# A change to a kernel

A Trainium2 kernel in raw Bass. Each change is traced through the code before it is run; then its result is given, and at the end why.

## The inputs

The reference program's inputs, by name, type and shape:

~~~text
x: float32 [4, 512, 256]
ctx_1024: float32 [4, 512, 256]
g_xattn: float32 [2]
g_ffn: float32 [2]
L0_xattn_Wq: float32 [256, 256]
L0_xattn_bq: float32 [256]
L0_xattn_Wk: float32 [256, 256]
L0_xattn_bk: float32 [256]
L0_xattn_Wv: float32 [256, 256]
L0_xattn_bv: float32 [256]
L0_xattn_Wo: float32 [256, 256]
L0_xattn_bo: float32 [256]
L0_ffn_router_w: float32 [8, 256]
L0_ffn_router_b: float32 [8]
L0_ffn_expert_weights: float32 [8, 256, 256]
L1_xattn_Wq: float32 [256, 256]
L1_xattn_bq: float32 [256]
L1_xattn_Wk: float32 [256, 256]
L1_xattn_bk: float32 [256]
L1_xattn_Wv: float32 [256, 256]
L1_xattn_bv: float32 [256]
L1_xattn_Wo: float32 [256, 256]
L1_xattn_bo: float32 [256]
L1_ffn_w1: float32 [1024, 256]
L1_ffn_w2: float32 [256, 1024]
~~~

## The kernel

This version passes the check below. Parts that the changes do not touch are left out, as marked.

~~~python
from contextlib import ExitStack
import concourse.bass as bass
from concourse import mybir
F32 = mybir.dt.float32
F32R = mybir.dt.float32r
BF16 = mybir.dt.bfloat16
U32 = mybir.dt.uint32
ALU = mybir.AluOpType
ACT = mybir.ActivationFunctionType
AX = mybir.AxisListType
RADD = bass.bass_isa.ReduceOp.add
P = 128
B, S, D = 4, 512, 256
H, DH = 16, 16
L = 2
NP = L * B
NT = S // P
NC = D // P
NE = 8
HID = 4 * D
GH = 4
NG = H // GH
# ... lines 23 to 25 left out
HALF = 64
LEAD = 6
RING = 2
LN_EPS = 1e-5
MOE_EPS = 1e-10
# ... lines 31 to 37 stand in the diff
    def __call__(self, kind, mult=1, add=0):
        return mult * self.n.get(kind, 0) + add
    def piece(self):
        return sum(self.n.get(k, 0) for k in XKINDS)
# ... lines 42 to 49 left out
def work_table():
    at = {}
    def put(p, s, *items):
# ... lines 53 to 129 stand in the diff
        p, u = G // H, G % H
        w = G + LEAD
        if 0 <= w < NP * H:
            out.append(("S", (w, half)))
        if 0 <= G < NP * H:
# ... lines 135 to 148 left out
        out += work.get(slot, [])
    return out
def walk(ops, n):
    ops.get("INIT", lambda: None)()
    for kind, args in table():
# ... lines 154 to 159 stand in the diff
            return ctx.enter_context(nc.sbuf_tensor(name, shape, dt))
        def ps(name, shape, dt=F32):
            return ctx.enter_context(nc.psum_tensor(name, shape, dt))
        def sem(name):
            return ctx.enter_context(nc.semaphore(name))
        kd = nc.dram_tensor("kd", [NP, NC, P, SLOTS, S], F32, kind="Internal").ap()
        qd = nc.dram_tensor("qd", [NP, NC, P, SLOTS, S], F32, kind="Internal").ap()
        wq = [sb(f"wq{l}", [P, NC, D]) for l in range(L)]
        wk = [sb(f"wk{l}", [P, NC, D]) for l in range(L)]
        wv = [sb(f"wv{l}", [P, NC, D]) for l in range(L)]
        wo = [sb(f"wo{l}", [P, NC, D]) for l in range(L)]
        bqc = sb("bqc", [P, L, NC])
        bkc = sb("bkc", [P, L, NC])
        bvb = sb("bvb", [P, L, D])
        bob = sb("bob", [P, L, D])
        rwt = sb("rwt", [P, NC, NE])
        rbb = sb("rbb", [P, NE])
        moe = sb("moe", [P, NC, NE * D])
        w1q = sb("w1q", [P, NC, HID], BF16)
# ... lines 179 to 183 left out
        wmean = sb("wmean", [P, 2])
        wth = sb("wth", [P, 4])
# ... lines 186 to 191 stand in the diff
        ks = sb("ks", [P, H // 2, S], F32R)
        vg = sb("vg", [P, 2, NT, H, 32])
        pt = sb("pt", [P, RING, GH, S])
# ... lines 195 to 199 left out
        on = sb("on", [P, NT, D])
        ont = sb("ont", [P, NC, S])
        xs = sb("xs", [P, B, NT, D])
        xn = sb("xn", [P, NT, D])
# ... lines 204 to 210 stand in the diff
        rt = sb("rt", [P, 5, NT, NE])
        re = sb("re", [P, NT, 2, NE])
        rsm = sb("rsm", [P, 8, NT])
        ridx = sb("ridx", [P, NT, 8], U32)
# ... lines 215 to 220 stand in the diff
        xi = sb("xi", [P, NT, D], BF16)
        xit = sb("xit", [P, NC, S], BF16)
        am = sb("am", [P, 6, NT])
        psS = ps("psS", [P, 2, S])
        psT = ps("psT", [P, 2, S])
        psO = ps("psO", [P, S])
        psA = ps("psA", [P, S])
        psX = ps("psX", [P, 2, S])
        c_k = [sem(f"c_k{l}") for l in range(L)]
        c_q = [sem(f"c_q{l}") for l in range(L)]
        c_v = [sem(f"c_v{l}") for l in range(L)]
        c_o = sem("c_o")
        c_gates = sem("c_gates")
        c_bo = sem("c_bo")
        c_rt = sem("c_rt")
        c_moe = sem("c_moe")
        c_raw = sem("c_raw")
        c_pool = sem("c_pool")
        c_tanh = sem("c_tanh")
        d_ctx = [sem(f"d_ctx{r}") for r in range(2)]
        d_x = [sem(f"d_x{b}") for b in range(B)]
# ... lines 242 to 253 left out
        pe_xt = sem("pe_xt")
# ... lines 255 to 258 left out
        pe_xb = sem("pe_xb")
        pe_f1 = sem("pe_f1")
        pe_ht = sem("pe_ht")
        pe_f2 = sem("pe_f2")
        a_exp = sem("a_exp")
# ... lines 264 to 267 left out
        a_ot = sem("a_ot")
        a_rexp = sem("a_rexp")
# ... lines 270 to 275 stand in the diff
        v_quant = sem("v_quant")
        v_max = sem("v_max")
        v_norm = sem("v_norm")
        v_vv = sem("v_vv")
        v_st = sem("v_st")
        v_op = sem("v_op")
        v_rt = sem("v_rt")
        v_me = sem("v_me")
        v_xq = sem("v_xq")
# ... lines 285 to 307 stand in the diff
            return d.rearrange("(c p) o -> p c o", p=P)
        def tokens(a, b):
            return a[b].rearrange("(t p) d -> p t d", p=P)
        block = ctx.enter_context(nc.Block())
        @block.sync
        def _(sp):
            n = Count()
            due = Due()
            def load(dst, src, sm):
                sp.dma_start(dst, src).then_inc(sm, 16)
            def init():
                load(xs[:, 0], tokens(x, 0), d_x[0])
                load(wk[0][:], weight(Wk[0]), c_k[0])
# ... lines 321 to 330 stand in the diff
                if due(pe_split, n("SPLIT")):
                    sp.wait_ge(pe_split, n("SPLIT"))
                load(ctxb[:, p % 2], weight(ctxT[p % B]), d_ctx[p % 2])
            def split(what, p, c):
                i = n("SPLIT")
                at, pr = (kd if what == "K" else qd)[p], parts[:, i % 2]
# ... lines 337 to 344 left out
            def reload(p, g):
                c, r0 = g // 2, g % 2 * GH * DH
# ... lines 347 to 358 left out
            def max_rows(g):
# ... lines 360 to 362 left out
                for k in range(MP):
                    for half in range(2):
                        row, src = HALF * half + KR + k, k * GH * NT + half * 2 * NT
                        sp.dma_start(qs[row:row + 1, 2 * g:2 * g + 2, :].bitcast(F32)
                                     .rearrange("p h (t q) -> p (h t) q", q=P),
                                     mt[src:src + 2 * NT, i % 2, :]).then_inc(d_m[i % 2], 16)
            def xout(b, t):
# ... lines 370 to 376 stand in the diff
        def _(pool):
            n = Count()
# ... lines 379 to 446 stand in the diff
                p1, p2 = (mp[:, i % 2, k * w:(k + 1) * w] for k in range(MP))
                top = mx[:, i % 2].rearrange("p a b -> p (a b)")
# ... lines 449 to 452 left out
                g.tensor_copy(p1.bitcast(F32R), top).then_inc(p_m, 1)
                if due(p_m, 2 * i + 1):
                    pool.wait_ge(p_m, 2 * i + 1)
                g.tensor_tensor(p2.bitcast(F32R), top, p1, ALU.subtract).then_inc(p_m, 1)
            def abs_all():
# ... lines 458 to 486 stand in the diff
            due = Due()
# ... lines 488 to 494 stand in the diff
                if last[b]:
                    if due(*last[b]):
                        pe.wait_ge(*last[b])
                sm, mult, add = freed[kind]
                last[b] = (sm, n(kind, mult, add))
                return psX[:, b, :]
            def init():
                if due(c_pool, POOL_ID):
                    pe.wait_ge(c_pool, POOL_ID)
            def split(what, p, c):
                l = p // B
                o = bank("SPLIT")
                if what == "Q":
                    if due(c_q[l], 32):
                        pe.wait_ge(c_q[l], 32)
                    if due(a_xt, n("XT")):
                        pe.wait_ge(a_xt, n("XT"))
                    w, src = wq[l], xnt
# ... lines 513 to 520 stand in the diff
                i.then_inc(pe_split, 1)
            def vv(p, half):
                l = p // B
                o = bank("VV")
                if due(c_v[l], 32):
                    pe.wait_ge(c_v[l], 32)
                if due(d_ctx[p % 2], 16 * (p // 2 + 1)):
                    pe.wait_ge(d_ctx[p % 2], 16 * (p // 2 + 1))
                for t in range(2):
                    for k in range(NC):
                        i = mm(o[:, t * D:(t + 1) * D], ctxb[:, p % 2, k, (2 * half + t) * P:(2 * half + t + 1) * P],
                               wv[l][:, k, :], start=k == 0, stop=k == NC - 1)
# ... lines 533 to 540 stand in the diff
            def s_pair(w, half):
                g, a, k = w // GH % NG, w % GH // 2, 2 * (w % 2) + half
                if w % GH == 0 and half == 0:
# ... lines 544 to 549 left out
                for r in range(2):
                    at = HALF * r
# ... lines 552 to 554 left out
            def t_pair(G, half):
                g, k, no = G // GH % NG, G % GH, G // GH
                if k == 0 and half == 0:
                    if due(d_m[no % 2], 64 * (no // 2 + 1)):
# ... lines 559 to 564 stand in the diff
                           qs[at:at + KR + MP, 2 * g + half, :], start=True, stop=True)
                i.then_inc(pe_t, 1)
            def pv_quad(s):
                p, g, k = s // H, s // GH % NG, s % GH
                if due(a_exp, 2 * (s + 1)):
                    pe.wait_ge(a_exp, 2 * (s + 1))
# ... lines 571 to 629 left out
            def experts(b, t, e2):
                o = bank("ME")
                if due(c_moe, 32):
                    pe.wait_ge(c_moe, 32)
                for k in range(NC):
# ... lines 635 to 666 stand in the diff
            def f2(b, t):
                o = bank("F2")
                if due(a_ht, n("F2") + 1):
                    pe.wait_ge(a_ht, n("F2") + 1)
# ... lines 671 to 677 left out
        def _(act):
# ... lines 679 to 681 left out
            def bank():
                return psX[:, n.piece() % 2, :]
            def load(dst, src, sm):
                act.dma_start(dst, src).then_inc(sm, 16)
            def init():
# ... lines 687 to 710 stand in the diff
            def split(what, p, c):
                o = bank()
                i, l = n("SPLIT"), p // B
                bias = (bkc if what == "K" else bqc)[:, l, c:c + 1]
                if due(pe_split, i + 1):
                    act.wait_ge(pe_split, i + 1)
                if due((c_k if what == "K" else c_q)[l], 32):
                    act.wait_ge((c_k if what == "K" else c_q)[l], 32)
                if due(p_split, i - 1):
                    act.wait_ge(p_split, i - 1)
                if due(d_p[i % 2], 32 * (i // 2)):
# ... lines 722 to 727 stand in the diff
                    act.wait_ge(pe_xt, n("XT") + 1)
                if due(pe_split, n("SPLIT")):
                    act.wait_ge(pe_split, n("SPLIT"))
                if due(pe_me, n("ME")):
                    act.wait_ge(pe_me, n("ME"))
                if due(pe_rt, n("RT")):
                    act.wait_ge(pe_rt, n("RT"))
                a(xnt[:, c, :], o, ACT.Copy).then_inc(a_xt, 1)
# ... lines 736 to 755 left out
            def mt_(g):
# ... lines 757 to 761 left out
                a(mt[:, i % 2, :].bitcast(F32R), psA[0:MP * GH * NT, 0:P], ACT.Copy).then_inc(a_mt, 1)
            def router():
# ... lines 764 to 785 stand in the diff
                if due(pe_ht, i + 1):
                    act.wait_ge(pe_ht, i + 1)
                if due(pe_f2, i - 1):
# ... lines 789 to 795 stand in the diff
            due = Due()
# ... lines 797 to 803 stand in the diff
                    dve.wait_ge(c_bo, 32)
                for l in range(L):
                    v.tensor_scalar(bob[:, l, :], bob[:, l, :], gt[:, l:l + 1], None, ALU.mult).then_inc(v_bob, 1)
            def stats(b, t):
                i = n("ST")
                r = i // NT % 2
                if due(d_x[b], 16):
                    dve.wait_ge(d_x[b], 16)
                if due(v_op, n("OP")):
                    dve.wait_ge(v_op, n("OP"))
                if due(v_me, n("ME", 2)):
                    dve.wait_ge(v_me, n("ME", 2))
                if due(v_st, 2 * i - 2 * NT):
                    dve.wait_ge(v_st, 2 * i - 2 * NT)
# ... lines 818 to 825 stand in the diff
                l = p // B
                if due(pe_vv, n("VV") + 1):
                    dve.wait_ge(pe_vv, n("VV") + 1)
                if due(c_pool, POOL_VG):
                    dve.wait_ge(c_pool, POOL_VG)
                if due(c_v[l], 32):
                    dve.wait_ge(c_v[l], 32)
# ... lines 833 to 838 left out
            def raw(k):
                return hh[:, 2 * k:2 * k + 2, :].rearrange("p a b -> p (a b)")
            def abs_sum(k):
# ... lines 842 to 844 left out
            def scales():
# ... lines 846 to 939 left out
            def router3():
# ... lines 941 to 978 left out
                if due(v_me, n("ME", 2)):
                    dve.wait_ge(v_me, n("ME", 2))
                v.tensor_tensor(coef[:], re[:, :, 0, :], re[:, :, 1, :], ALU.add).then_inc(v_rt, 1)
            def experts(b, t, e2):
# ... lines 983 to 990 stand in the diff
                    e = 2 * e2 + k
                    if e:
                        if due(v_me, n("ME", 2, k)):
# ... lines 994 to 1027 stand in the diff
                v.tensor_scalar(big, big, Q_EPS, None, ALU.max).then_inc(v_hq, 1)
                if due(v_hq, i + 2):
                    dve.wait_ge(v_hq, i + 2)
                v.tensor_scalar(deq, big, dqf[:, 1:2], None, ALU.mult).then_inc(v_hq, 1)
                v.reciprocal(inv, big).then_inc(v_hq, 1)
                if due(v_hq, i + 4):
                    dve.wait_ge(v_hq, i + 4)
                v.tensor_scalar(inv, inv, 127.0, None, ALU.mult).then_inc(v_hq, 1)
            def f2(b, t):
# ... lines 1037 to 1049 stand in the diff
    import numpy as np
    import concourse.bacc as bacc
    from concourse.bass_utils import run_bass_kernel_spmd
# ... lines 1053 to 1067 left out
    ctxT = arg("ctxT", np.asarray(inputs["ctx_1024"]).transpose(0, 2, 1))
    gx, gf = arg("g_xattn", inputs["g_xattn"]), arg("g_ffn", inputs["g_ffn"])
    wq, bq, wk, bk = both("Wq", True), both("bq", True), both("Wk", True), both("bk", True)
    wv, bv, wo, bo = both("Wv", True), both("bv", False), both("Wo", True), both("bo", False)
    rw = arg("router_w", np.asarray(inputs["L0_ffn_router_w"]).T)
    rb = arg("router_b", inputs["L0_ffn_router_b"])
    ew = arg("experts", np.asarray(inputs["L0_ffn_expert_weights"]).transpose(1, 0, 2).reshape(D, NE * D))
    w1 = arg("w1", np.asarray(inputs["L1_ffn_w1"]).T)
    w2 = arg("w2", np.asarray(inputs["L1_ffn_w2"]).T)
# ... lines 1077 to 1080 left out
~~~

## The check

Each version is built for the chip and then run in the instruction-level simulator with its race detector on. The run must end, and the outputs must be finite and agree with the reference within bounds. A version can fail by a data race, a semaphore race, a deadlock, NaN or inf, wrong values, a read of memory that it has not written, or a refusal by the build. The simulator fills memory that was never written with NaN and refuses most reads of bytes that still belong to an earlier tile. The race detector takes semaphore waits and drains, with what follows from them, as order. Queue order serves between TensorE's matmuls and transposes, except in the row-tile case below; on another engine it does not order a compute instruction's write after an earlier compute instruction's read, whatever the distance. It also counts as data races, when nothing orders them, two engines on one PSUM bank and 32-partition quadrant, reads included; two matmuls from different row tiles of one tiling mode into one bank and quadrant; and two Pool instructions in which different Q7 cores both read or both write the same 16 partitions, the cores being counted from each operand's start partition. A wait on an engine's compute instruction covers its earlier compute instructions. Most reads of SBUF or PSUM bytes last written under another tensor's name are refused, padding included.

## Change 1, to the kernel above

~~~diff
--- before.py
+++ after.py
@@ -31,7 +31,7 @@
 Q_EPS = 1e-5
 MAGIC = 12582912.0
 SCALE = DH ** -0.5
-XKINDS = ("SPLIT", "VV", "XT", "OT", "OP", "RT", "ME", "XB", "F1", "HT", "F2")
+XKINDS = ("SPLIT", "VV", "XT", "OT", "OP", "RT", "ME", "XB", "HT", "F2")
 class Count:
     def __init__(self):
         self.n = {}
@@ -53,77 +53,102 @@
         at.setdefault(2 * H * p + s, []).extend(items)
     def st(p, s, b, *tiles):
         put(p, s, *[("ST", (b, t)) for t in tiles])
+    def pair(p, s, kind, *args, step=1):
+        for c in range(NC):
+            put(p, s + c * step, (kind, (*args, c)))
+    lead = -1
+    put(lead, 20, ("SPLIT", ("K", 0, 1)))
+    put(lead, 21, ("SPLIT", ("Q", 0, 1)))
+    pair(lead, 22, "VV", 0)
+    for t in range(NT):
+        st(lead, 20 + t, 1, t)
+        st(lead, 24 + t, 2, t)
+        st(0, t, 3, t)
+    put(lead, 22, ("LD", ("bo",)), ("BOB", ()))
+    put(lead, 23, ("LN", (1, 0, NT)), ("LD", ("raw",)))
+    put(lead, 24, ("LD", ("k1",)), ("BIAS", (0, 0)))
+    put(lead, 26, ("LN", (2, 0, NT)), ("LD", ("x3",)))
+    put(lead, 26, ("RELOAD", (0, 2)))
+    put(lead, 27, ("RELOAD", (0, 3)), ("BIAS", (1, 0)))
+    pair(lead, 24, "XT")
+    pair(lead, 26, "SPLIT", "Q", 1)
+    pair(lead, 28, "XT")
+    pair(lead, 30, "SPLIT", "Q", 2)
+    pair(0, 0, "SPLIT", "K", 1, step=2)
+    pair(0, 1, "VV", 1, step=2)
+    put(0, 3, ("LN", (3, 0, NT)), ("LD", ("o",)))
+    put(0, 4, ("BIAS", (2, 0)))
+    pair(0, 5, "XT")
+    pair(0, 7, "SPLIT", "Q", 3)
+    put(0, 8, ("LD", ("rt",)), ("BIAS", (3, 0)))
+    pair(0, 10, "SPLIT", "K", 4)
+    put(0, 12, ("CTX", (2,)), ("LD", ("moe",)))
+    pair(0, 13, "SPLIT", "K", 5)
+    put(0, 15, ("CTX", (3,)), ("LD", ("v1",)), ("LD", ("q1",)))
+    pair(0, 17, "SPLIT", "K", 2, step=2)
+    pair(0, 21, "SPLIT", "K", 3, step=2)
+    put(0, 9, ("ABS", (0,)))
+    put(0, 12, ("ABS", (1,)))
+    put(0, 15, ("ABSALL", ()))
+    put(0, 20, ("SCALES", ()))
     for k in range(2):
-        put(-1, 20 + k, ("VV", (0, k)))
-    for t in range(NT):
-        st(-1, 22 + t, 1, t)
-        st(-1, 28 + t, 2, t)
-        st(0, 4 + t, 3, t)
-    put(-1, 25, ("LN", (1, 0)))
-    put(-1, 31, ("LN", (2, 0)))
-    put(0, 8, ("LN", (3, 0)))
-    for p, s, q, b in ((-1, 27, 29, 1), (0, 2, 4, 2), (0, 11, 13, 3)):
-        for c in range(NC):
-            put(p, s + c, ("XT", (c,)))
-            put(p, q + c, ("SPLIT", ("Q", b, c)))
-    put(0, 1, ("SPLIT", ("K", 1, 0)))
-    put(0, 9, ("SPLIT", ("K", 1, 1)))
-    put(0, 6, ("VV", (1, 0)))
-    put(0, 7, ("VV", (1, 1)))
-    for k in range(2):
-        put(0, 16 + 2 * k, ("ABS", (k,)))
         for i in range(2):
-            put(0, 24 + 4 * k + 2 * i, ("QUANT", (k, i)))
-    put(0, 19, ("ABSALL", ()))
-    put(0, 22, ("SCALES", ()))
-    for p in range(1, NP + 1):
+            put(0, 22 + 4 * k + 2 * i, ("QUANT", (k, i)))
+    for p in range(1, NP):
         l, b = (p - 1) // B, (p - 1) % B
         if p < NP - 1:
-            put(p, 1, ("SPLIT", ("K", p + 1, 0)))
             put(p, 2, ("VV", (p + 1, 0)))
-            put(p, 9, ("VV", (p + 1, 1)))
-            put(p, 15 if l == 0 else 13, ("SPLIT", ("K", p + 1, 1)))
-            if p < NP - 2:
+            put(p, 14 if l == 0 else 11, ("VV", (p + 1, 1)))
+            if p + 1 >= B + 2:
+                put(p, 0, ("SPLIT", ("K", p + 1, 0)))
+                put(p, 12, ("SPLIT", ("K", p + 1, 1)))
+            if 2 <= p < NP - 2:
                 put(p, 4, ("CTX", (p + 2,)))
         if 2 <= p <= B + 1:
             st(p, 0, p - 2, NT - 1)
-            put(p, 0, ("LN", (p - 2, 1)))
-            for c in range(NC):
-                put(p, 3 + c, ("XT", (c,)))
-                put(p, 10 + c, ("SPLIT", ("Q", B + p - 2, c)))
-        for c in range(NC):
-            put(p, 5 + c, ("OT", (c,)))
-            put(p, 7 + c, ("OP", (l, b, c)))
-        st(p, 8, b, 0, 1)
-        st(p, 9, b, 2, 3)
-        put(p, 9, ("LN", (b, None)))
+            put(p, 0, ("LN", (p - 2, 0, NT)))
+            pair(p, 3, "XT")
+            pair(p, 9, "SPLIT", "Q", B + p - 2)
+            put(p, 20, ("BIAS", (p - 2, 1)))
+        pair(p, 5, "OT")
+        pair(p, 7, "OP", l, b)
+        st(p, 7, b, 0, 1)
+        st(p, 8, b, 2, 3)
+        put(p, 8, ("LN", (b, 0, NT)))
         if l == 0:
-            put(p, 12, ("XT", (0,)))
-            put(p, 13, ("XT", (1,)))
-            put(p, 14, ("RT", ()), ("R1", ()))
-            put(p, 15, ("R2", ()))
-            put(p, 16, ("R3", ()))
+            pair(p, 11, "XT")
+            put(p, 13, ("RT", ()), ("R1", ()))
+            put(p, 14, ("R2", ()))
+            put(p, 15, ("R3", ()))
             for k in range(NT * NE // 2):
                 put(p, 16 + k, ("ME", (b, k // (NE // 2), k % (NE // 2))))
             for t in range(NT - 1):
                 st(p, 20 + 4 * t, b, t)
         else:
-            put(p, 12, ("XQ", ()))
-            put(p, 15, ("XB", ()))
-            put(p, 16, *[("F1", (t, k)) for t in range(NT) for k in range(HID // S)])
+            put(p, 11, ("XQ", (0, NT)))
+            put(p, 13, ("XB", (0, NT)))
+            put(p, 14, *[("F1", (t,)) for t in range(NT)])
             for t in range(NT):
-                put(p, 17 + 2 * t, ("HQ", (t,)))
-                put(p, 19 + 2 * t, ("HT", (t,)))
-                put(p, 20 + 2 * t, ("F2", (b, t)))
-                put(p, 21 + 2 * t, ("XOUT", (b, t)))
-    put(0, 3, ("CTX", (2,)))
+                put(p, 15 + 3 * t, ("HQ", (t,)))
+                put(p, 17 + 3 * t, ("HT", (t,)))
+                put(p, 18 + 3 * t, ("F2", (b, t)))
+                put(p, 19 + 3 * t, ("XOUT", (b, t)))
+    b = B - 1
+    put(NP, 1, ("GELU", ()))
+    pair(NP, 3, "OT")
+    put(NP, 4, ("OP", (1, b, 0)), ("ST", (b, 0)), ("ST", (b, 1)), ("LN", (b, 0, 2)))
+    put(NP, 4, ("OP", (1, b, 1)), ("ST", (b, 2)), ("ST", (b, 3)), ("LN", (b, 2, 4)))
+    put(NP, 5, ("XQ", (0, 2)), ("XB", (0, 2)), ("XQ", (2, 4)), ("F1", (0,)), ("F1", (1,)), ("XB", (2, 4)))
+    put(NP, 6, ("HQ", (0,)), ("F1", (2,)), ("HQ", (1,)), ("F1", (3,)), ("HT", (0,)), ("HQ", (2,)), ("F2", (b, 0)))
+    put(NP, 7, ("HT", (1,)), ("XOUT", (b, 0)), ("HQ", (3,)), ("F2", (b, 1)), ("XOUT", (b, 1)))
+    for t in (2, 3):
+        put(NP, 8, ("HT", (t,)), ("F2", (b, t)), ("XOUT", (b, t)))
     return at
 def table():
-    out = [("ST", (0, t)) for t in range(NT)] + [("LN", (0, 0))]
-    out += [("SPLIT", ("K", 0, c)) for c in range(NC)]
+    out = [("ST", (0, t)) for t in range(NT)] + [("SPLIT", ("K", 0, 0)), ("LN", (0, 0, NT)), ("LD", ("x1",))]
     out += [("XT", (c,)) for c in range(NC)]
-    out += [("SPLIT", ("Q", 0, c)) for c in range(NC)]
-    out += [("RELOAD", (0, g)) for g in range(NG)]
+    out += [("SPLIT", ("Q", 0, 0)), ("RELOAD", (0, 0)), ("RELOAD", (0, 1))]
+    out += [("LD", ("v0",)), ("LD", ("ctx1",)), ("LD", ("x2",))]
     work = work_table()
     for slot in range(-2 * LEAD, 2 * H * (NP + 1)):
         G, half = slot // 2, slot % 2
@@ -154,6 +179,8 @@
         if kind in ops:
             ops[kind](*args)
         n.n[kind] = n.n.get(kind, 0) + 1
+        if kind in ("LN", "XQ", "XB"):
+            n.n[kind + " tiles"] = n.n.get(kind + " tiles", 0) + args[-1] - args[-2]
 def build(nc, x, ctxT, g_xattn, g_ffn, Wq, bq, Wk, bk, Wv, bv, Wo, bo, rw, rb, ew, w1, w2, out):
     with ExitStack() as ctx:
         def sb(name, shape, dt=F32):
@@ -186,6 +213,7 @@
         dqf = sb("dqf", [P, 2])
         identf = sb("identf", [P, P])
         identb = sb("identb", [P, P], BF16)
+        negm = sb("negm", [P, 1])
         halfs = sb("halfs", [P, NT])
         iota8 = sb("iota8", [P, NE])
         qs = sb("qs", [P, H // 2, S], F32R)
@@ -204,7 +232,7 @@
         xnt = sb("xnt", [P, NC, S])
         st = sb("st", [P, NT, 6])
         mv = sb("mv", [P, 2, NT, 2])
-        lnw = sb("lnw", [P, 4, NT])
+        lnw = sb("lnw", [P, 2, 6, NT])
         ctxb = sb("ctxb", [P, 2, NC, S])
         qf = sb("qf", [P, 2, S])
         parts = sb("parts", [P, 2, 2, S])
@@ -215,6 +243,7 @@
         ridf = sb("ridf", [P, NT, 2])
         rw2 = sb("rw2", [P, NT, 2])
         coef = sb("coef", [P, NT, NE])
+        junk = sb("junk", [P, 1])
         hh = sb("hh", [P, NT, HID])
         hq = sb("hq", [P, 2, HID], BF16)
         hqt = sb("hqt", [P, 2, HID // P, P], BF16)
@@ -270,6 +299,10 @@
         a_xb = sem("a_xb")
         a_f1 = sem("a_f1")
         a_ht = sem("a_ht")
+        a_xn = sem("a_xn")
+        a_xi = sem("a_xi")
+        a_hq = sem("a_hq")
+        a_junk = sem("a_junk")
         v_bob = sem("v_bob")
         v_abs = sem("v_abs")
         v_scale = sem("v_scale")
@@ -285,23 +318,24 @@
         v_hq = sem("v_hq")
         v_f2 = sem("v_f2")
         p_m = sem("p_m")
+        p_ln = sem("p_ln")
         p_split = sem("p_split")
-        p_ln = sem("p_ln")
-        p_xn = sem("p_xn")
         p_xb = sem("p_xb")
         p_sum = sem("p_sum")
         p_xq = sem("p_xq")
         p_hq = sem("p_hq")
         R1_OPS, R2_OPS, R3_OPS = 3, 11, 13
         RT_OPS = R1_OPS + R2_OPS + R3_OPS
-        LN_OPS = 6
+        LN_OPS = 8
         XQ_OPS = 5
         HQ_OPS = 5
-        POOL_KS, POOL_ID, POOL_VG, POOL_ALL = 1, 3, 5, 8
+        POOL_ID, POOL_KS, POOL_HALFS, POOL_VG, POOL_ALL = 2, 3, 5, 6, 9
         split_no = {}
         for kind, args in table():
             if kind == "SPLIT":
                 split_no[args] = len(split_no)
+        def ctx_of(p):
+            return p - B if p in (B, B + 1) else p
         def rows(v, w):
             return v.rearrange("(a n) -> a n", a=1).to_broadcast([P, w])
         def weight(d):
@@ -321,10 +355,37 @@
                 load(bkc[:, 0, :], bk[0], c_k[0])
                 load(wq[0][:], weight(Wq[0]), c_q[0])
                 load(bqc[:, 0, :], bq[0], c_q[0])
-                load(xs[:, 1], tokens(x, 1), d_x[1])
-                load(ctxb[:, 1], weight(ctxT[1]), d_ctx[1])
-                load(xs[:, 2], tokens(x, 2), d_x[2])
-                load(xs[:, 3], tokens(x, 3), d_x[3])
+            def later(what):
+                if what in ("x1", "x2", "x3"):
+                    b = int(what[1])
+                    load(xs[:, b], tokens(x, b), d_x[b])
+                elif what == "ctx1":
+                    load(ctxb[:, 1], weight(ctxT[1]), d_ctx[1])
+                elif what in ("v0", "v1"):
+                    l = int(what[1])
+                    load(wv[l][:], weight(Wv[l]), c_v[l])
+                    load(bvb[:, l, :], rows(bv[l], D), c_v[l])
+                elif what == "k1":
+                    load(wk[1][:], weight(Wk[1]), c_k[1])
+                    load(bkc[:, 1, :], bk[1], c_k[1])
+                elif what == "q1":
+                    load(wq[1][:], weight(Wq[1]), c_q[1])
+                    load(bqc[:, 1, :], bq[1], c_q[1])
+                elif what == "bo":
+                    for l in range(L):
+                        load(bob[:, l, :], rows(bo[l], D), c_bo)
+                elif what == "o":
+                    for l in range(L):
+                        load(wo[l][:], weight(Wo[l]), c_o)
+                elif what == "rt":
+                    load(rwt[:], weight(rw), c_rt)
+                    load(rbb[:], rows(rb, NE), c_rt)
+                elif what == "moe":
+                    for c in range(NC):
+                        load(moe[:, c, :], ew[c * P:(c + 1) * P, :], c_moe)
+                else:
+                    load(hh[:, 0:2, :], weight(w1), c_raw)
+                    load(hh[:, 2:4, :].rearrange("p a (b o) -> p (a b) o", o=D), weight(w2), c_raw)
             def ctx_load(p):
                 if due(pe_vv, n("VV")):
                     sp.wait_ge(pe_vv, n("VV"))
@@ -370,7 +431,8 @@
                 if due(v_f2, n("F2")):
                     sp.wait_ge(v_f2, n("F2"))
                 sp.dma_start(out[b, t * P:(t + 1) * P, :], xs[:, b, t, :]).then_inc(d_out, 16)
-            walk({"INIT": init, "CTX": ctx_load, "SPLIT": split, "RELOAD": reload, "MT": max_rows, "XOUT": xout}, n)
+            walk({"INIT": init, "LD": later, "CTX": ctx_load, "SPLIT": split, "RELOAD": reload, "MT": max_rows,
+                  "XOUT": xout}, n)
             if due(d_out, 16 * n("XOUT")):
                 sp.wait_ge(d_out, 16 * n("XOUT"))
         @block.gpsimd
@@ -379,68 +441,68 @@
             due = Due()
             g = nc.gpsimd
             def init():
-                g.memset(ks[:].bitcast(F32), -1.0).then_inc(c_pool, 1)
                 g.memset(identf[:], 0.0).then_inc(c_pool, 1)
-                if due(c_pool, 2):
-                    pool.wait_ge(c_pool, 2)
+                if due(c_pool, 1):
+                    pool.wait_ge(c_pool, 1)
                 g.affine_select(out=identf[:], in_=identf[:], compare_op=ALU.not_equal, fill=1.0, base=0,
                                 pattern=[[-1, P]], channel_multiplier=1).then_inc(c_pool, 1)
+                g.memset(ks[:].bitcast(F32), -1.0).then_inc(c_pool, 1)
+                g.memset(negm[:], -MAGIC).then_inc(c_pool, 1)
                 g.memset(halfs[:], -0.5).then_inc(c_pool, 1)
                 g.memset(vg[:], 1.0).then_inc(c_pool, 1)
                 g.memset(identb[:], 0.0).then_inc(c_pool, 1)
-                if due(c_pool, 6):
-                    pool.wait_ge(c_pool, 6)
+                if due(c_pool, 7):
+                    pool.wait_ge(c_pool, 7)
                 g.affine_select(out=identb[:], in_=identb[:], compare_op=ALU.not_equal, fill=1.0, base=0,
                                 pattern=[[-1, P]], channel_multiplier=1).then_inc(c_pool, 1)
                 g.iota(iota8[:], pattern=[[1, NE]], base=0, channel_multiplier=0,
                        allow_small_or_imprecise_dtypes=True).then_inc(c_pool, 1)
-                if due(c_pool, POOL_ALL):
-                    pool.wait_ge(c_pool, POOL_ALL)
             def split(what, p, c):
                 i = n("SPLIT")
                 if due(a_split, 2 * (i + 1)):
                     pool.wait_ge(a_split, 2 * (i + 1))
                 g.tensor_tensor(parts[:, i % 2, 1, :].bitcast(F32R), qf[:, i % 2, :], parts[:, i % 2, 0, :],
                                 ALU.subtract).then_inc(p_split, 1)
-            def ln(b, bias):
-                i = n("LN")
-                if due(v_st, 2 * NT * (i + 1)):
-                    pool.wait_ge(v_st, 2 * NT * (i + 1))
-                ve, r0, t0, r1 = (lnw[:, k, :] for k in range(4))
-                if due(p_xn, NT * i):
-                    pool.wait_ge(p_xn, NT * i)
-                g.tensor_scalar(ve, mv[:, i % 2, :, 1], LN_EPS, None, ALU.add).then_inc(p_ln, 1)
-                if due(p_ln, LN_OPS * i + 1):
-                    pool.wait_ge(p_ln, LN_OPS * i + 1)
-                g.tensor_tensor(r0, ve, halfs[:], ALU.pow).then_inc(p_ln, 1)
-                if due(p_ln, LN_OPS * i + 2):
-                    pool.wait_ge(p_ln, LN_OPS * i + 2)
-                g.tensor_tensor(t0, r0, r0, ALU.mult).then_inc(p_ln, 1)
-                if due(p_ln, LN_OPS * i + 3):
-                    pool.wait_ge(p_ln, LN_OPS * i + 3)
-                g.tensor_tensor(t0, t0, ve, ALU.mult).then_inc(p_ln, 1)
-                if due(p_ln, LN_OPS * i + 4):
-                    pool.wait_ge(p_ln, LN_OPS * i + 4)
-                g.tensor_scalar(t0, t0, -0.5, 1.5, ALU.mult, ALU.add).then_inc(p_ln, 1)
-                if due(p_ln, LN_OPS * i + 5):
-                    pool.wait_ge(p_ln, LN_OPS * i + 5)
-                g.tensor_tensor(r1, r0, t0, ALU.mult).then_inc(p_ln, 1)
-                if due(p_ln, LN_OPS * i + 6):
-                    pool.wait_ge(p_ln, LN_OPS * i + 6)
-                if due(pe_xt, n("XT")):
-                    pool.wait_ge(pe_xt, n("XT"))
-                if due(p_xq, (NT + 1) * n("XQ")):
-                    pool.wait_ge(p_xq, (NT + 1) * n("XQ"))
-                for t in range(NT):
-                    g.tensor_scalar(xn[:, t, :], xs[:, b, t, :], mv[:, i % 2, t, 0:1], lnw[:, 3, t:t + 1], ALU.subtract,
-                                    ALU.mult).then_inc(p_xn, 1)
-                if bias is not None:
-                    if due(p_xn, NT * (i + 1)):
-                        pool.wait_ge(p_xn, NT * (i + 1))
-                    if due(v_bob, L):
-                        pool.wait_ge(v_bob, L)
-                    g.tensor_tensor(xs[:, b], xs[:, b], bob[:, bias:bias + 1, :].to_broadcast([P, NT, D]), ALU.add
-                                    ).then_inc(p_xb, 1)
+            def ln(b, t0, t1):
+                i = (n("ST") - 1) // NT % 2
+                k = n("LN", LN_OPS)
+                mean, var = mv[:, i, t0:t1, 0], mv[:, i, t0:t1, 1]
+                r0, t, minus, r1, nb, ve = (lnw[:, i, q, t0:t1] for q in range(6))
+                if due(v_st, 2 * n("ST")):
+                    pool.wait_ge(v_st, 2 * n("ST"))
+                if due(c_pool, POOL_HALFS):
+                    pool.wait_ge(c_pool, POOL_HALFS)
+                if due(a_xn, n("LN tiles") - NT):
+                    pool.wait_ge(a_xn, n("LN tiles") - NT)
+                g.tensor_scalar(ve, var, LN_EPS, None, ALU.add).then_inc(p_ln, 1)
+                if due(p_ln, k + 1):
+                    pool.wait_ge(p_ln, k + 1)
+                g.tensor_tensor(r0, ve, halfs[:, t0:t1], ALU.pow).then_inc(p_ln, 1)
+                if due(p_ln, k + 2):
+                    pool.wait_ge(p_ln, k + 2)
+                g.tensor_tensor(t, r0, r0, ALU.mult).then_inc(p_ln, 1)
+                if due(p_ln, k + 3):
+                    pool.wait_ge(p_ln, k + 3)
+                g.tensor_tensor(t, t, ve, ALU.mult).then_inc(p_ln, 1)
+                if due(p_ln, k + 4):
+                    pool.wait_ge(p_ln, k + 4)
+                g.tensor_scalar(t, t, -0.5, 1.5, ALU.mult, ALU.add).then_inc(p_ln, 1)
+                g.tensor_scalar(minus, mean, -1.0, None, ALU.mult).then_inc(p_ln, 1)
+                if due(p_ln, k + 5):
+                    pool.wait_ge(p_ln, k + 5)
+                g.tensor_tensor(r1, r0, t, ALU.mult).then_inc(p_ln, 1)
+                if due(p_ln, k + 7):
+                    pool.wait_ge(p_ln, k + 7)
+                g.tensor_tensor(nb, minus, r1, ALU.mult).then_inc(p_ln, 1)
+            def bias(b, l):
+                if due(v_bob, L):
+                    pool.wait_ge(v_bob, L)
+                if due(v_me, n("ME", 2)):
+                    pool.wait_ge(v_me, n("ME", 2))
+                if due(a_xn, n("LN tiles")):
+                    pool.wait_ge(a_xn, n("LN tiles"))
+                g.tensor_tensor(xs[:, b], xs[:, b], bob[:, l:l + 1, :].to_broadcast([P, NT, D]), ALU.add
+                                ).then_inc(p_xb, 1)
             def m():
                 i = n("M")
                 w = GH * NT
@@ -458,29 +520,17 @@
                 if due(v_abs, 2):
                     pool.wait_ge(v_abs, 2)
                 g.partition_all_reduce(wtot[:], wsum[:], P, RADD).then_inc(p_sum, 1)
-            def xq():
-                i = n("XQ")
-                if due(v_xq, XQ_OPS * (i + 1)):
-                    pool.wait_ge(v_xq, XQ_OPS * (i + 1))
-                for t in range(NT):
+            def xq(t0, t1):
+                if due(v_xq, n("XQ", XQ_OPS, XQ_OPS)):
+                    pool.wait_ge(v_xq, n("XQ", XQ_OPS, XQ_OPS))
+                for t in range(t0, t1):
                     g.tensor_scalar(xn[:, t, :], xn[:, t, :], am[:, 1, t:t + 1], MAGIC, ALU.mult, ALU.add
                                     ).then_inc(p_xq, 1)
-                if due(p_xq, (NT + 1) * i + NT):
-                    pool.wait_ge(p_xq, (NT + 1) * i + NT)
-                if due(pe_xb, n("XB")):
-                    pool.wait_ge(pe_xb, n("XB"))
-                g.tensor_scalar(xi[:], xn[:], MAGIC, None, ALU.subtract).then_inc(p_xq, 1)
             def hquant(t):
-                i = n("HQ")
-                if due(v_hq, HQ_OPS * (i + 1)):
-                    pool.wait_ge(v_hq, HQ_OPS * (i + 1))
+                if due(v_hq, n("HQ", HQ_OPS, HQ_OPS)):
+                    pool.wait_ge(v_hq, n("HQ", HQ_OPS, HQ_OPS))
                 g.tensor_scalar(hh[:, t, :], hh[:, t, :], am[:, 5, t:t + 1], MAGIC, ALU.mult, ALU.add).then_inc(p_hq, 1)
-                if due(p_hq, 2 * i + 1):
-                    pool.wait_ge(p_hq, 2 * i + 1)
-                if due(pe_ht, i - 1):
-                    pool.wait_ge(pe_ht, i - 1)
-                g.tensor_scalar(hq[:, i % 2, :], hh[:, t, :], MAGIC, None, ALU.subtract).then_inc(p_hq, 1)
-            walk({"INIT": init, "SPLIT": split, "LN": ln, "M": m, "ABSALL": abs_all, "XQ": xq, "HQ": hquant}, n)
+            walk({"INIT": init, "SPLIT": split, "LN": ln, "BIAS": bias, "M": m, "ABSALL": abs_all, "XQ": xq, "HQ": hquant}, n)
         @block.tensor
         def _(pe):
             n = Count()
@@ -488,7 +538,7 @@
             mm = nc.tensor.matmul
             freed = {"SPLIT": (a_split, 2, 2), "VV": (v_vv, 1, 1), "XT": (a_xt, 1, 1), "OT": (a_ot, 1, 1),
                      "OP": (v_op, 1, 1), "RT": (v_rt, RT_OPS, 1), "ME": (v_me, 2, 2), "XB": (a_xb, 1, 1),
-                     "F1": (a_f1, 1, 1), "HT": (a_ht, 1, 1), "F2": (v_f2, 1, 1)}
+                     "HT": (a_ht, 1, 1), "F2": (v_f2, 1, 1)}
             last = [None, None]
             def bank(kind):
                 b = n.piece() % 2
@@ -513,8 +563,8 @@
                 else:
                     if due(c_k[l], 32):
                         pe.wait_ge(c_k[l], 32)
-                    if due(d_ctx[p % 2], 16 * (p // 2 + 1)):
-                        pe.wait_ge(d_ctx[p % 2], 16 * (p // 2 + 1))
+                    if due(d_ctx[p % 2], 16 * (ctx_of(p) // 2 + 1)):
+                        pe.wait_ge(d_ctx[p % 2], 16 * (ctx_of(p) // 2 + 1))
                     w, src = wk[l], ctxb[:, p % 2]
                 for k in range(NC):
                     i = mm(o, w[:, k, c * P:(c + 1) * P], src[:, k, :], start=k == 0, stop=k == NC - 1)
@@ -533,8 +583,8 @@
                 i.then_inc(pe_vv, 1)
             def xt(c):
                 o = bank("XT")
-                if due(p_xn, n("LN", NT)):
-                    pe.wait_ge(p_xn, n("LN", NT))
+                if due(a_xn, n("LN tiles")):
+                    pe.wait_ge(a_xn, n("LN tiles"))
                 for t in range(NT):
                     i = nc.tensor.transpose(o[:, t * P:(t + 1) * P], xn[:, t, c * P:(c + 1) * P], identf[:])
                 i.then_inc(pe_xt, 1)
@@ -559,6 +609,8 @@
                         pe.wait_ge(d_m[no % 2], 64 * (no // 2 + 1))
                 if due(a_exp, n("T")):
                     pe.wait_ge(a_exp, n("T"))
+                if due(a_f1, n("F1")):
+                    pe.wait_ge(a_f1, n("F1"))
                 for r in range(2):
                     at = HALF * r
                     i = mm(psT[:, r, :], ks[at:at + KR + MP, 2 * g + half, k * P:(k + 1) * P],
@@ -635,32 +687,46 @@
                     i = mm(o, xnt[:, k, t * P:(t + 1) * P], moe[:, k, e2 * S:(e2 + 1) * S],
                            start=k == 0, stop=k == NC - 1)
                 i.then_inc(pe_me, 1)
-            def xb():
+            def xb(t0, t1):
                 o = bank("XB").bitcast(BF16)
+                w = (t1 - t0) * P
                 if due(c_pool, POOL_ALL):
                     pe.wait_ge(c_pool, POOL_ALL)
-                if due(p_xq, (NT + 1) * n("XQ")):
-                    pe.wait_ge(p_xq, (NT + 1) * n("XQ"))
+                if due(a_xi, n("XB") + 1):
+                    pe.wait_ge(a_xi, n("XB") + 1)
                 for c in range(NC):
-                    for t in range(NT):
-                        i = nc.tensor.transpose(o[:, c * S + t * P:c * S + (t + 1) * P], xi[:, t, c * P:(c + 1) * P],
-                                                identb[:])
+                    for t in range(t0, t1):
+                        at = c * w + (t - t0) * P
+                        i = nc.tensor.transpose(o[:, at:at + P], xi[:, t, c * P:(c + 1) * P], identb[:])
                 i.then_inc(pe_xb, 1)
-            def f1(t, half):
-                o = bank("F1")
+            def f1(t):
+                i = n("F1")
+                if t % 2 == 0:
+                    for b in range(2):
+                        if due(*last[b]):
+                            pe.wait_ge(*last[b])
+                        last[b] = (a_f1, i + 1)
+                    o = psX
+                else:
+                    if due(a_exp, n("T")):
+                        pe.wait_ge(a_exp, n("T"))
+                    if due(a_f1, i - 1):
+                        pe.wait_ge(a_f1, i - 1)
+                    o = psT
                 if due(a_xb, n("XB")):
                     pe.wait_ge(a_xb, n("XB"))
                 if due(v_quant, 8):
                     pe.wait_ge(v_quant, 8)
-                for k in range(NC):
-                    i = mm(o, xit[:, k, t * P:(t + 1) * P], w1q[:, k, half * S:(half + 1) * S],
-                           start=k == 0, stop=k == NC - 1)
-                i.then_inc(pe_f1, 1)
+                for half in range(2):
+                    for k in range(NC):
+                        m = mm(o[:, half, :], xit[:, k, t * P:(t + 1) * P], w1q[:, k, half * S:(half + 1) * S],
+                               start=k == 0, stop=k == NC - 1)
+                m.then_inc(pe_f1, 1)
             def ht(t):
                 i = n("HT")
                 o = bank("HT").bitcast(BF16)
-                if due(p_hq, 2 * (i + 1)):
-                    pe.wait_ge(p_hq, 2 * (i + 1))
+                if due(a_hq, i + 1):
+                    pe.wait_ge(a_hq, i + 1)
                 for k in range(HID // P):
                     m = nc.tensor.transpose(o[:, k * P:(k + 1) * P], hq[:, i % 2, k * P:(k + 1) * P], identb[:])
                 m.then_inc(pe_ht, 1)
@@ -687,24 +753,6 @@
                 load(ctxb[:, 0], weight(ctxT[0]), d_ctx[0])
                 load(gate[:, 0:2], rows(g_xattn, 2), c_gates)
                 load(gate[:, 2:4], rows(g_ffn, 2), c_gates)
-                load(bob[:, 0, :], rows(bo[0], D), c_bo)
-                load(bob[:, 1, :], rows(bo[1], D), c_bo)
-                load(wv[0][:], weight(Wv[0]), c_v[0])
-                load(bvb[:, 0, :], rows(bv[0], D), c_v[0])
-                for l in range(L):
-                    load(wo[l][:], weight(Wo[l]), c_o)
-                load(rwt[:], weight(rw), c_rt)
-                load(rbb[:], rows(rb, NE), c_rt)
-                load(hh[:, 0:2, :], weight(w1), c_raw)
-                load(hh[:, 2:4, :].rearrange("p a (b o) -> p (a b) o", o=D), weight(w2), c_raw)
-                for c in range(NC):
-                    load(moe[:, c, :], ew[c * P:(c + 1) * P, :], c_moe)
-                load(wk[1][:], weight(Wk[1]), c_k[1])
-                load(bkc[:, 1, :], bk[1], c_k[1])
-                load(wq[1][:], weight(Wq[1]), c_q[1])
-                load(bqc[:, 1, :], bq[1], c_q[1])
-                load(wv[1][:], weight(Wv[1]), c_v[1])
-                load(bvb[:, 1, :], rows(bv[1], D), c_v[1])
                 if due(c_gates, 32):
                     act.wait_ge(c_gates, 32)
                 a(gt[:], gate[:], ACT.Tanh).then_inc(c_tanh, 1)
@@ -722,6 +770,15 @@
                     act.wait_ge(d_p[i % 2], 32 * (i // 2))
                 a(qf[:, i % 2, :], o, ACT.Identity, bias=bias).then_inc(a_split, 1)
                 a(parts[:, i % 2, 0, :].bitcast(F32R), o, ACT.Identity, bias=bias).then_inc(a_split, 1)
+            def ln(b, t0, t1):
+                i = (n("ST") - 1) // NT
+                if due(p_ln, n("LN", LN_OPS, LN_OPS)):
+                    act.wait_ge(p_ln, n("LN", LN_OPS, LN_OPS))
+                if due(pe_xt, n("XT")):
+                    act.wait_ge(pe_xt, n("XT"))
+                for t in range(t0, t1):
+                    a(xn[:, t, :], xs[:, b, t, :], ACT.Identity, bias=lnw[:, i % 2, 4, t:t + 1],
+                      scale=lnw[:, i % 2, 3, t:t + 1]).then_inc(a_xn, 1)
             def xt(c):
                 o = bank()
                 if due(pe_xt, n("XT") + 1):
@@ -764,22 +821,43 @@
                 if due(v_rt, n("R1", RT_OPS) + R1_OPS):
                     act.wait_ge(v_rt, n("R1", RT_OPS) + R1_OPS)
                 a(rt[:, 2], rt[:, 1], ACT.Exp).then_inc(a_rexp, 1)
-            def xb():
-                o = bank().bitcast(BF16)
+            def xq(t0, t1):
+                if due(c_pool, POOL_ALL):
+                    act.wait_ge(c_pool, POOL_ALL)
+                if due(p_xq, n("XQ tiles") + t1 - t0):
+                    act.wait_ge(p_xq, n("XQ tiles") + t1 - t0)
+                if due(pe_xb, n("XB")):
+                    act.wait_ge(pe_xb, n("XB"))
+                a(xi[:, t0:t1, :], xn[:, t0:t1, :], ACT.Identity, bias=negm[:]).then_inc(a_xi, 1)
+            def xb(t0, t1):
+                w = t1 - t0
+                o = bank().bitcast(BF16)[:, 0:NC * w * P]
                 if due(pe_xb, n("XB") + 1):
                     act.wait_ge(pe_xb, n("XB") + 1)
-                if due(pe_f1, n("F1")):
-                    act.wait_ge(pe_f1, n("F1"))
-                a(xit[:].rearrange("p c t -> p (c t)"), o, ACT.Copy).then_inc(a_xb, 1)
-            def f1(t, half):
-                o = bank()
+                if t0 == 0:
+                    if due(pe_f1, n("F1")):
+                        act.wait_ge(pe_f1, n("F1"))
+                a(xit[:, :, t0 * P:t1 * P], o.rearrange("p (c t) -> p c t", c=NC), ACT.Copy).then_inc(a_xb, 1)
+            def f1(t):
                 if due(pe_f1, n("F1") + 1):
                     act.wait_ge(pe_f1, n("F1") + 1)
-                if due(p_hq, n("HQ", 2)):
-                    act.wait_ge(p_hq, n("HQ", 2))
+                if due(a_hq, n("HQ")):
+                    act.wait_ge(a_hq, n("HQ"))
                 if due(v_quant, 8):
                     act.wait_ge(v_quant, 8)
-                a(hh[:, t, half * S:(half + 1) * S], o, ACT.Gelu, scale=am[:, 2, t:t + 1]).then_inc(a_f1, 1)
+                a(hh[:, t, :], (psX if t % 2 == 0 else psT)[:].rearrange("p a b -> p (a b)"), ACT.Gelu,
+                  scale=am[:, 2, t:t + 1]).then_inc(a_f1, 1)
+            def hquant(t):
+                i = n("HQ")
+                if due(p_hq, i + 1):
+                    act.wait_ge(p_hq, i + 1)
+                if due(pe_ht, i - 1):
+                    act.wait_ge(pe_ht, i - 1)
+                a(hq[:, i % 2, :], hh[:, t, :], ACT.Identity, bias=negm[:]).then_inc(a_hq, 1)
+            def gelu_table():
+                if due(c_pool, POOL_ALL):
+                    act.wait_ge(c_pool, POOL_ALL)
+                a(junk[:], negm[:], ACT.Gelu).then_inc(a_junk, 1)
             def ht(t):
                 o = bank().bitcast(BF16)
                 i = n("HT")
@@ -789,7 +867,7 @@
                     act.wait_ge(pe_f2, i - 1)
                 a(hqt[:, i % 2].rearrange("p k t -> p (k t)"), o, ACT.Copy).then_inc(a_ht, 1)
             walk({"INIT": init, "SPLIT": split, "XT": xt, "T": exps, "OE": oe, "MT": mt_, "OT": ot, "R1": router,
-                  "XB": xb, "F1": f1, "HT": ht}, n)
+                  "LN": ln, "XQ": xq, "XB": xb, "F1": f1, "HQ": hquant, "HT": ht, "GELU": gelu_table}, n)
         @block.vector
         def _(dve):
             n = Count()
@@ -797,7 +875,7 @@
             v = nc.vector
             def bank():
                 return psX[:, n.piece() % 2, :]
-            def init():
+            def scale_bo():
                 if due(c_tanh, 1):
                     dve.wait_ge(c_tanh, 1)
                 if due(c_bo, 32):
@@ -818,8 +896,8 @@
                 v.bn_stats(st[:, t, :], xs[:, b, t, :]).then_inc(v_st, 1)
                 if due(v_st, 2 * i + 1):
                     dve.wait_ge(v_st, 2 * i + 1)
-                if due(p_xn, NT * (i // NT - 1)):
-                    dve.wait_ge(p_xn, NT * (i // NT - 1))
+                if due(p_ln, LN_OPS * (i // NT - 1)):
+                    dve.wait_ge(p_ln, LN_OPS * (i // NT - 1))
                 v.bn_aggr(mv[:, r, t, :], st[:, t, :]).then_inc(v_st, 1)
             def vv(p, half):
                 o = bank()
@@ -983,8 +1061,8 @@
                 o = bank()
                 if due(pe_me, n("ME") + 1):
                     dve.wait_ge(pe_me, n("ME") + 1)
-                if due(p_xn, n("LN", NT)):
-                    dve.wait_ge(p_xn, n("LN", NT))
+                if due(a_xn, n("LN tiles")):
+                    dve.wait_ge(a_xn, n("LN tiles"))
                 if due(v_rt, n("R3", RT_OPS)):
                     dve.wait_ge(v_rt, n("R3", RT_OPS))
                 for k in range(2):
@@ -994,34 +1072,33 @@
                             dve.wait_ge(v_me, n("ME", 2, k))
                     v.scalar_tensor_tensor(out=xs[:, b, t, :], in0=o[:, k * D:(k + 1) * D], scalar=coef[:, t, e:e + 1],
                                            in1=xs[:, b, t, :], op0=ALU.mult, op1=ALU.add).then_inc(v_me, 1)
-            def xq():
+            def xq(t0, t1):
                 i = n("XQ", XQ_OPS)
-                if due(p_xn, n("LN", NT)):
-                    dve.wait_ge(p_xn, n("LN", NT))
+                top, inv, deq = (am[:, k, t0:t1] for k in range(3))
+                if due(a_xn, n("LN tiles", 1, t1 - NT)):
+                    dve.wait_ge(a_xn, n("LN tiles", 1, t1 - NT))
                 if due(a_f1, n("F1")):
                     dve.wait_ge(a_f1, n("F1"))
                 if due(v_scale, 5):
                     dve.wait_ge(v_scale, 5)
-                v.tensor_reduce(am[:, 0, :], xn[:], AX.X, ALU.max, apply_absolute_value=True).then_inc(v_xq, 1)
+                v.tensor_reduce(top, xn[:, t0:t1, :], AX.X, ALU.max, apply_absolute_value=True).then_inc(v_xq, 1)
                 if due(v_xq, i + 1):
                     dve.wait_ge(v_xq, i + 1)
-                v.tensor_scalar(am[:, 0, :], am[:, 0, :], Q_EPS, None, ALU.max).then_inc(v_xq, 1)
+                v.tensor_scalar(top, top, Q_EPS, None, ALU.max).then_inc(v_xq, 1)
                 if due(v_xq, i + 2):
                     dve.wait_ge(v_xq, i + 2)
-                v.tensor_scalar(am[:, 2, :], am[:, 0, :], dqf[:, 0:1], None, ALU.mult).then_inc(v_xq, 1)
-                v.reciprocal(am[:, 1, :], am[:, 0, :]).then_inc(v_xq, 1)
+                v.tensor_scalar(deq, top, dqf[:, 0:1], None, ALU.mult).then_inc(v_xq, 1)
+                v.reciprocal(inv, top).then_inc(v_xq, 1)
                 if due(v_xq, i + 4):
                     dve.wait_ge(v_xq, i + 4)
-                v.tensor_scalar(am[:, 1, :], am[:, 1, :], 127.0, None, ALU.mult).then_inc(v_xq, 1)
+                v.tensor_scalar(inv, inv, 127.0, None, ALU.mult).then_inc(v_xq, 1)
             def hquant(t):
                 i = n("HQ", HQ_OPS)
                 big, inv, deq = am[:, 4, t:t + 1], am[:, 5, t:t + 1], am[:, 3, t:t + 1]
-                if due(a_f1, n("F1", 1, 2 * t + 2 - 2 * NT)):
-                    dve.wait_ge(a_f1, n("F1", 1, 2 * t + 2 - 2 * NT))
+                if due(a_f1, n("HQ") + 1):
+                    dve.wait_ge(a_f1, n("HQ") + 1)
                 if due(v_f2, n("F2")):
                     dve.wait_ge(v_f2, n("F2"))
-                if due(p_hq, n("HQ", 2, -2 * (NT - 1))):
-                    dve.wait_ge(p_hq, n("HQ", 2, -2 * (NT - 1)))
                 v.tensor_reduce(big, hh[:, t, :], AX.X, ALU.max, apply_absolute_value=True).then_inc(v_hq, 1)
                 if due(v_hq, i + 1):
                     dve.wait_ge(v_hq, i + 1)
@@ -1037,13 +1114,13 @@
                 o = bank()
                 if due(pe_f2, n("F2") + 1):
                     dve.wait_ge(pe_f2, n("F2") + 1)
-                if due(p_xn, n("LN", NT)):
-                    dve.wait_ge(p_xn, n("LN", NT))
+                if due(a_xn, n("LN tiles")):
+                    dve.wait_ge(a_xn, n("LN tiles"))
                 if due(v_hq, n("HQ", HQ_OPS)):
                     dve.wait_ge(v_hq, n("HQ", HQ_OPS))
                 v.scalar_tensor_tensor(out=xs[:, b, t, :], in0=o[:, 0:D], scalar=am[:, 3, t:t + 1],
                                        in1=xs[:, b, t, :], op0=ALU.mult, op1=ALU.add).then_inc(v_f2, 1)
-            walk({"INIT": init, "ST": stats, "VV": vv, "ABS": abs_sum, "SCALES": scales, "QUANT": quant, "S": maxima,
+            walk({"BOB": scale_bo, "ST": stats, "VV": vv, "ABS": abs_sum, "SCALES": scales, "QUANT": quant, "S": maxima,
                   "NT": norm, "OP": op, "R1": router1, "R2": router2, "R3": router3, "ME": experts, "XQ": xq,
                   "HQ": hquant, "F2": f2}, n)
 def kernel(**inputs):
~~~

### Trace

1. Hunks in order.
- `XKINDS` and `freed` lose "F1": F1 no longer steps `n.piece()`.
- `work_table`/`table`: new order, new kinds LD, BIAS, BOB, GELU; LN, XQ, XB take tile ranges; pass NP written by hand.
- `walk`: adds "LN tiles", "XQ tiles", "XB tiles" counts.
- New tensors `negm`, `junk`; `lnw` becomes [P, 2, 6, NT]; semaphores `a_xn`, `a_xi`, `a_hq`, `a_junk` in, `p_xn` out; LN_OPS 8; new POOL_* counts; `ctx_of`.
- SP: loads move from both inits into `later`.
- Pool: init reordered, final `c_pool` wait dropped; `ln` writes only `lnw`; `bias` split off; `xq` and `hquant` lose their subtracts.
- PE: K split uses `ctx_of`; `xt` waits on `a_xn`; `t_pair` waits on `a_f1`; `xb` by range; `f1` fills both banks of `psX` or `psT`; `ht` waits on `a_hq`.
- ACT: new `ln`, `xq`, `hquant`, `gelu_table`; `xb`, `f1` reworked.
- DVE: `init` becomes BOB; waits move to `a_xn`, `p_ln`; `hquant` drops its `p_hq` wait.

2. Pool init counts: `identf` memset 1, select 2, `ks` 3, `negm` 4, `halfs` 5, `vg` 6, `identb` 7, select 8, iota 9. These equal POOL_ID 2, POOL_KS 3, POOL_HALFS 5, POOL_VG 6, POOL_ALL 9. ACT `xq` and `gelu_table` wait for 9 before reading `negm`; ACT `hquant` always follows an `xq`. `ln` waits for 5 before `halfs`.

3. Slots. With H = 16 and LEAD = 6 the loop starts at slot -12, which is `2*16*(-1) + 20`. The lead items use s = 20 to 31, so none is skipped. SP has no printed wait in `later`; each load is the first write of its buffer. Readers: "x3" precedes `st(0, t, 3, t)`, "raw" precedes ABS, "k1" precedes K4, "v1"/"q1" precede their uses in later passes.

4. `d_ctx` counts. ctx1 gives `d_ctx[1]` = 16; CTX2 and CTX3 (p0 s12, s15) give 32; CTX4 and CTX5 (p2, p3) 48; CTX6 and CTX7 64. K4 at p0 s10-11 has `ctx_of(4)` = 0, waits for 16 and reads `ctxb[:, 0]` = ctxT[0], which is 4 % B. CTX2 follows with `sp.wait_ge(pe_split, n("SPLIT"))`. K5 (s13-14) before CTX3 is the same case. K2 and K3 wait for 32, K6 (p5) for 64. VV2 falls at p1, before CTX4 at p2 s4; VV(3,1) at p2 s14, before CTX5 at p3; both are covered by the `pe_vv` wait. The counts agree.

5. Pool `ln` chain. `minus` is increment k+6; `nb` waits for k+7, which covers `minus` and `r1`; `r1` waits for k+5 for `t`. Parity `(n("ST")-1)//NT % 2`: first LN has n("ST") = 4, giving 0, as `r = i // NT % 2` does. At lead s26 tile 2 of batch 2 is put at 26 and tile 3 at 27: `st(lead, 24 + t, 2, t)` gives slots 24, 25, 26, 27, while `put(lead, 26, ("LN", (2, 0, NT)), ...)` stands in slot 26.

6. Does LN of batch 2 run before its last statistic? Table order of ST: four for batch 0 (i = 0-3); batch 1 at s20-23 (i = 4-7), LN1 put after the loop at s23, so n("ST") = 8, complete. Batch 2: s24 i = 8, s25 i = 9, s26 i = 10, then LN2 in s26, and s27 i = 11. At LN2, n("ST") = 11: parity 10 // 4 % 2 = 0, and Pool waits `v_st` >= 22, which covers `bn_aggr` of tiles 0 to 2 only. It then reads `mv[:, 0, 0:4, 1]` and `mv[:, 0, 0:4, 0]`, tile 3 included.

7. What orders the write of `mv[:, 0, 3, :]`? ST i = 11 has r = 0, t = 3. Its `bn_aggr` waits on `p_ln` >= `LN_OPS * (i // NT - 1)` = 8 * (2 - 1) = 8, the end of LN0 only. LN2's reads of `mv` are increments 17 and 22 of `p_ln`. Could another wait bring order? DVE items between are few: in s26 and s27 DVE has only ST i = 10 and i = 11; its printed waits are `d_x[2]`, `v_op`, `v_me`, `v_st` and that `p_ln`. Lines 818 to 825 are the diff's, with nothing more. So DVE's write is not after Pool's reads. In the other direction Pool waits for 22, and the write is increment 24; its other waits, `c_pool` 5 and `a_xn` >= 8 - 4 = 4, come from init and LN0's ACT side. Earlier Pool waits lie before s26 in the table and cannot cover increment 24. The read and the write of `mv[:, 0, 3, :]` are unordered both ways. The bytes were written by ST i = 3, so it is no read of unwritten memory; it is a data race between Pool and DVE, on every schedule.

8. The same slip reaches BIAS only later: BIAS(2,0) at p0 s4 waits `a_xn` >= 16, and LN3 behind it waited for `v_st` 32, so the `xs[:, 2]` reads by ST are covered. LN3 at p0 s3 follows ST t = 3 in the same slot, n("ST") = 16. BIAS(0,0) at s24 waits `a_xn` >= 8; BIAS(1,0) at s27 waits for 12.

9. Is anything earlier at fault? XT at s24-25 waits `a_xn` >= 8 (LN1); ACT's LN2 waits `pe_xt` >= 4 before overwriting `xn`. ACT `xt` at s28 waits `pe_split` for Q1's reads of `xnt`. RELOAD(0,2) at s26 follows K(0,1) and Q(0,1); its body is left out, as are SP's `parts` waits. BOB on DVE at s22 waits `c_bo` 32, loaded by SP in that slot with no dependence on DVE beyond earlier items, so no cycle forms.

10. F1 banks. Four F1 in one slot: t = 0 waits both `last` entries, sets them to (`a_f1`, i+1); t = 2 waits for that; t = 1 waits `a_exp` for the T readers of `psT`; t = 3 waits `a_f1` >= i-1, which is t = 1's Gelu. `t_pair` waits `a_f1` >= n("F1"). Each matmul writes S = 512 fp32, one bank. ACT's read spans two banks; the Trainium skill, "Advanced Engine Details and Errata", states that trn2 reads several PSUM banks in one instruction.

11. Tail pass. DVE `xq(0, 2)` waits "LN tiles" - 2, the first half. ST tiles 2 and 3 write `mv` columns apart from LN(0,2)'s. ACT `f1(2)` waits `a_hq` >= n("HQ"), its own earlier increments. `xb(2, 4)` writes `xit` columns 256-511 while F1(0), F1(1) read 0-255. The extra LN there makes the `p_ln` wait looser, but `OP` and earlier waits lie far behind it. Growth in SBUF is under 200 bytes a partition.

12. Weighing. The fault of steps 6 and 7 needs only the printed table and waits, arises in the lead slots before any pass, and holds on every schedule. Stale statistics for one tile would also spoil values, but those show only at the end. The forecast is a data race on `mv[:, 0, 3, :]` between Pool's `ln` and DVE's `bn_aggr`.

Verdict before the run: it fails with a data race (chance of passing: 3 in 100).

### Result

The version failed with a data race.

~~~text
RaceCondition: Single-core race (core 0)
WRITE(mv) without proper synchronization with prior op READ(mv) which is Pool instruction #36, but this WRITE is only synchronized with Pool instructions through #34.
Prior Instruction I-619 :  PL TensorScalarPtr wait:S[v_st]>=22 out=[dt.float32@lnw_set+20:[[48, 128], [1, 4]]] in=[dt.float32@mv_set+1:[[16, 128], [2, 4]], 0.00001] op0=AluOpType.add reverse0=False op1=AluOpType.bypass reverse1=False apply_transpose=False is_tensor_scalar_addr=False is_scalar_tensor_tensor=False is_tensor_tensor_scan=False negate_second_output=False  update:S[p_ln]++1
Current Instruction I-6053 : DVE BNStatsAggregate wait:S[v_st]>=23 out=[dt.float32@mv_set+6:[[16, 128], [1, 2]]] in=[dt.float32@st_set+18:[[24, 128], [1, 6]]]  update:S[v_st]++1
~~~

## Trying a fix

Steps 6 and 7 found it: Pool's `ve` read of `mv` waits `v_st` >= 22, while the DVE `BNStatsAggregate` at offset 6, tile 3, comes later. LN2 must follow the fourth statistic, in slot 27. The other printed LN entries already follow theirs.

~~~diff
--- before.py
+++ after.py
@@ -68,5 +68,5 @@
     put(lead, 23, ("LN", (1, 0, NT)), ("LD", ("raw",)))
     put(lead, 24, ("LD", ("k1",)), ("BIAS", (0, 0)))
-    put(lead, 26, ("LN", (2, 0, NT)), ("LD", ("x3",)))
+    put(lead, 27, ("LN", (2, 0, NT)), ("LD", ("x3",)))
     put(lead, 26, ("RELOAD", (0, 2)))
     put(lead, 27, ("RELOAD", (0, 3)), ("BIAS", (1, 0)))
~~~

In slot 27 the ST of tile 3 is put before LN2, so `n("ST")` is 12 and Pool waits for `v_st` >= 24, which covers all four writes. The parity stays 0, XT still follows at 28, and BIAS(1,0) still follows LN2. The load of x3 moves behind RELOAD(0,2), but before its first reader in pass 0. No count or space changes. The remaining risk is a later fault in this large change that the first race hid. Chance of passing: 85 in 100.

The patched version passed the check.

The run confirms the cause and the cure: LN2 now reads after batch 2's fourth statistic. It does not show what a chip would do, since the patched version was not run on one. Only an early start of LN2 and of the x3 load is given up, and no other printed LN entry needs mending. The pass covers the change as a whole and tests no other hunk alone.

## Why change 1 failed

The rule that decides the case is the check's own: a read and a write of the same bytes on two engines need an order by semaphore waits or drains, or by what follows from them, one way or the other.

In the kernel before the change, Pool's wait for `2 * NT * (i + 1)` supplied it. It counted whole batches, so Pool waited for the fourth statistic wherever LN stood in the table. `2 * n("ST")` counts only the statistics already listed.

A chip could be harmed too. The Trainium skill, "Trainium Architecture — The Big Picture", states that engines synchronise only through semaphores, so tile 3 of batch 2 could be normalised with batch 0's statistics (not run).

The trace in hindsight. The forecast of the trace was right, by the real cause; steps 5 to 7 decided it.

Step 7 is false in "DVE has only ST i = 10 and i = 11": both slots also carry an "S" item (w = 3), which DVE runs as `maxima`, whose body is left out. The message settles that doubt: the write is synchronised with Pool only through #34.

Step 11 is false in "makes the `p_ln` wait looser": no later ST group follows, so no wait changes.

Step 9 rested on the left-out RELOAD and SP's left-out `parts` waits; the patched version keeps them and passed.

To carry over. When a hand-written work table is reordered and a wait is computed from the running count, as `2 * n("ST")` is, list the slot of every producer and confirm that the consumer stands after the last one whose bytes it reads, or that another wait orders the two.
